# A change to a kernel

A Trainium2 kernel in raw Bass. Each change is traced through the code before it is run; then its result is given, and at the end why.

## The inputs

The reference program's inputs, by name, type and shape:

~~~text
x: float32 [16, 128, 256]
itok_B_0_6: int32 [16]
L0_cond_W: float32 [256, 256]
L0_cond_A: float32 [8, 16, 256]
L0_cond_Bm: float32 [8, 256, 16]
L0_cond_scalings: float32 [8]
L0_ffn_gate_w: float32 [32, 256]
L0_ffn_Wg: float32 [32, 256, 96]
L0_ffn_Wu: float32 [32, 256, 96]
L0_ffn_Wd: float32 [32, 96, 256]
L0_ffn_cWg: float32 [16, 256, 128]
L0_ffn_cWu: float32 [16, 256, 128]
L0_ffn_cWd: float32 [16, 128, 256]
~~~

## The kernel

This version passes the check below.

~~~python
from contextlib import ExitStack
import concourse.bass as bass
from concourse import mybir
F32 = mybir.dt.float32
F32R = mybir.dt.float32r
F16 = mybir.dt.float16
BF16 = mybir.dt.bfloat16
I32 = mybir.dt.int32
U32 = mybir.dt.uint32
ALU = mybir.AluOpType
ACT = mybir.ActivationFunctionType
PE_ENGINE = mybir.EngineType.PE
ACT_ENGINE = mybir.EngineType.Activation
AX_X = mybir.AxisListType.X
P = 128
TOP_K = 4
SMALL_SCALE = 0.05
UNROLL = 4
SIGMOID_FLOOR = -87.4
def moe_kernel(nc, x_blocks, x_rows, adapter_index, cond_w, cond_a, cond_b, scalings, gate,
               large_up, small_up, large_down, small_down, cond_rank, out):
    GROUPS, _, KC, _ = x_blocks.shape
    BLOCKS = GROUPS * UNROLL
    D = KC * P
    TOKENS = BLOCKS * P
    EXPERTS = gate.shape[2]
    CHUNKS = small_down.shape[1]
    INTER = large_down.shape[0]
    CINTER = small_down.shape[0]
    HID = INTER + CINTER
    RANK = cond_rank
    ADAPTERS = P // RANK
    TILES = (TOKENS * TOP_K + EXPERTS * (P - 1)) // P
    ITERS = -(-TILES // UNROLL)
    SPLIT_FIRST = CHUNKS * 5 // 8
    POOL_SPLITS = SPLIT_FIRST - 4
    LAST = TILES - (ITERS - 1) * UNROLL
    COLUMNS = ITERS * UNROLL
    POOL_HOTS = 3
    RING = 4
    ROW = D + 2 * EXPERTS
    H_RING, H_AHEAD = 2 * UNROLL, UNROLL + 1
    PIECES = 4
    RUN = BLOCKS * D // PIECES
    KEY_STEP = 2 * TOKENS
    FILLER, TAKEN = -1.0, -2.0
    BLOCK_EXPERTS, BLOCK_CHUNKS = EXPERTS // BLOCKS, CHUNKS // BLOCKS
    ROUTE_STEPS = 8
    WEIGH_STEPS = 3
    PLACE_STEPS = 5
    assert KEY_STEP * (EXPERTS + 1) < 1 << 24 and EXPERTS == 2 * CHUNKS and COLUMNS <= P - UNROLL and CINTER == P
    h_dram = nc.dram_tensor("h_rows", [TOKENS + UNROLL * P, ROW], F32).ap()
    y_dram = nc.dram_tensor("y_rows", [TOP_K * TOKENS + UNROLL * P, D], F32).ap()
    with ExitStack() as ctx:
        def sb(name, shape, dt=F32):
            return ctx.enter_context(nc.sbuf_tensor(name, shape, dt))
        def sem(name):
            return ctx.enter_context(nc.semaphore(name))
        bank = [ctx.enter_context(nc.psum_tensor(f"bank{i}", [P, 512], F32)) for i in range(8)]
        with nc.sbuf_tensor("y_back", [P, TOP_K, BLOCKS * D], F32) as y_back:
            pass
        w_large_up = sb("w_large_up", [P, EXPERTS, KC, 2 * INTER])
        w_large_down = sb("w_large_down", [INTER, EXPERTS, D])
        w_small_down = sb("w_small_down", [P, CHUNKS, D])
        with nc.sbuf_tensor("w_small_up", [P, CHUNKS, KC, 2 * CINTER], F32) as w_small_up:
            pass
        w_low = sb("w_low", [P, CHUNKS, KC, 2 * CINTER], F32R)
        with ExitStack() as early:
            def sb_early(name, shape, dt=F32):
                return early.enter_context(nc.sbuf_tensor(name, shape, dt))
            w_cond = sb_early("w_cond", [P, KC, D])
            w_a = sb_early("w_a", [P, KC, P])
            w_b = sb_early("w_b", [P, D])
            w_gate = sb_early("w_gate", [P, KC, EXPERTS])
            iota_row = sb_early("iota_row", [P, P])
            ones = sb_early("ones", [P, P], BF16)
            not_earlier = sb_early("not_earlier", [P, P], BF16)
            reset_b = sb_early("reset_b", [P, EXPERTS, UNROLL])
            index_sb = sb_early("index_sb", [P, BLOCKS], I32)
            scaling_sb = sb_early("scaling_sb", [P, 1])
            index_a = sb_early("index_a", [P, BLOCKS])
            index_b = sb_early("index_b", [P, BLOCKS])
            index_c = sb_early("index_c", [P, BLOCKS])
            adapter_scale = sb_early("adapter_scale", [P, BLOCKS])
            xa = sb_early("xa", [P, UNROLL, P])
            hT = sb_early("hT", [P, KC, UNROLL, P])
            exp_neg = sb_early("exp_neg", [P, UNROLL, EXPERTS])
            shifted = sb_early("shifted", [P, UNROLL, EXPERTS])
            probs = sb_early("probs", [P, UNROLL, EXPERTS])
            picked = sb_early("picked", [P, UNROLL, EXPERTS])
            sums = sb_early("sums", [P, 3, UNROLL])
            chosen_rows = sb_early("chosen_rows", [P, UNROLL, EXPERTS])
            rank = sb_early("rank", [P, UNROLL, EXPERTS])
            row_base = sb_early("row_base", [P, BLOCKS])
            score = sb_early("score", [P, UNROLL, EXPERTS + 8 - TOP_K])
            marked = sb_early("marked", [P, UNROLL, EXPERTS + 8 - TOP_K])
            top8 = sb_early("top8", [P, UNROLL, 8])
            wanted = sb_early("wanted", [P, UNROLL, 8])
            chosen = sb_early("chosen", [P, EXPERTS, UNROLL], BF16)
            chosen_sum = sb_early("chosen_sum", [P, EXPERTS, UNROLL], BF16)
            chosen_before = sb_early("chosen_before", [P, GROUPS + 1, EXPERTS], BF16)
            keyed = sb_early("keyed", [P, UNROLL, EXPERTS])
            group_key = sb_early("group_key", [P, UNROLL, EXPERTS])
            top_key = sb_early("top_key", [P, UNROLL, 8])
            key_int = sb_early("key_int", [P, 2, UNROLL, TOP_K], I32)
        with ExitStack() as late:
            def sb_late(name, shape, dt=F32):
                return late.enter_context(nc.sbuf_tensor(name, shape, dt))
            sb_late("place_of_early", [P, SPLIT_FIRST, KC, 2 * CINTER])
            iota_half = sb_late("iota_half", [P, P], F16)
            empty_value = sb_late("empty_value", [P, COLUMNS])
            zeros = sb_late("zeros", [P, P], F16)
            expert_key = sb_late("expert_key", [P, EXPERTS])
            tiles_int = sb_late("tiles_int", [P, 2, EXPERTS], I32)
            expert_tiles = sb_late("expert_tiles", [P, EXPERTS])
            tile_end = sb_late("tile_end", [P, EXPERTS])
            slot_base = sb_late("slot_base", [P, EXPERTS])
            key = sb_late("key", [P, BLOCKS, EXPERTS])
            key_base = sb_late("key_base", [P, EXPERTS])
            top_slot = sb_late("top_slot", [P, BLOCKS, 8])
            slot_int = sb_late("slot_int", [P, 2, BLOCKS, TOP_K], I32)
            tile_hot = sb_late("tile_hot", [P, RING, TOP_K, COLUMNS], F16)
            past = sb_late("past", [P, EXPERTS])
            empty = sb_late("empty", [P, COLUMNS])
        w_high = sb("w_high", [P, CHUNKS, KC, 2 * CINTER], F32R)
        with nc.sbuf_tensor("xT", [P, GROUPS, KC, UNROLL * P], F32) as xT:
            pass
        x_back = sb("x_back", [P, BLOCKS * D])
        part_index = sb("part_index", [P, 1])
        identity = sb("identity", [P, P])
        reset_e = sb("reset_e", [P, UNROLL, EXPERTS])
        slot_row = sb("slot_row", [P, BLOCKS, TOP_K])
        slot_tile = sb("slot_tile", [P, BLOCKS, TOP_K], F16)
        token_value = sb("token_value", [P, BLOCKS])
        tile_expert = sb("tile_expert", [P, 1])
        expert_table = sb("expert_table", [1, ITERS, 2 * UNROLL], I32)
        scatter_index = sb("scatter_index", [P, UNROLL], I32)
        gather_table = sb("gather_table", [P, COLUMNS], I32)
        with nc.sbuf_tensor("h_sb", [P, H_RING, ROW], F32) as h_sb:
            pass
        h_tile = sb("h_tile", [P, H_RING, ROW])
        spare_zeros = sb("spare_zeros", [P, D + EXPERTS])
        spare_index = sb("spare_index", [P, UNROLL, EXPERTS])
        with nc.sbuf_tensor("row_hot", [P, BLOCKS, TOP_K, P], F16) as row_hot:
            pass
        y_sb = sb("y_sb", [P, UNROLL, D])
        tileT = sb("tileT", [P, 2, KC, P])
        tileT_high = sb("tileT_high", [P, 2, KC, P], F32R)
        tileT_low = sb("tileT_low", [P, 2, KC, P], F32R)
        silu_g = sb("silu_g", [P, 2, HID])
        hidden = sb("hidden", [P, 2, HID])
        hiddenT = sb("hiddenT", [P, 2, 2, P])
        small_loaded = sem("small_loaded")
        weights_loaded = sem("weights_loaded")
        small_down_loaded = sem("small_down_loaded")
        small_up_loaded = sem("small_up_loaded")
        w_high_made = sem("w_high_made")
        low_by_pool = sem("low_by_pool")
        low_by_vector = sem("low_by_vector")
        spare_rows_made = sem("spare_rows_made")
        spare_rows_stored = sem("spare_rows_stored")
        x_rows_loaded = sem("x_rows_loaded")
        rank_step = sem("rank_step")
        pieces_loaded = [[sem(f"pieces_loaded{n}_{k}") for k in range(TOP_K)] for n in range(PIECES)]
        high_made = sem("high_made")
        low_made = sem("low_made")
        iotas_made = sem("iotas_made")
        constants_made = sem("constants_made")
        x_loaded = [sem(f"x_loaded{g}") for g in range(GROUPS)]
        xa_ready = sem("xa_ready")
        xa_scaled = sem("xa_scaled")
        hT_ready = sem("hT_ready")
        hT_copied = sem("hT_copied")
        rows_ready = sem("rows_ready")
        rows_copied = sem("rows_copied")
        weights_put = sem("weights_put")
        h_stored = [sem(f"h_stored{g}") for g in range(GROUPS)]
        logits_ready = sem("logits_ready")
        route_step = sem("route_step")
        clamped_ready = sem("clamped_ready")
        shifted_ready = sem("shifted_ready")
        exp_ready = sem("exp_ready")
        probs_ready = sem("probs_ready")
        probs_read = sem("probs_read")
        chosen_ready = sem("chosen_ready")
        positions_ready = sem("positions_ready")
        positions_read = sem("positions_read")
        place_step = sem("place_step")
        weigh_step = sem("weigh_step")
        rows_placed = sem("rows_placed")
        pool_row_hots = sem("pool_row_hots")
        vector_row_hots = sem("vector_row_hots")
        counts_ready = sem("counts_ready")
        vec = sem("vec")
        tile_hots = sem("tile_hots")
        hots_used = sem("hots_used")
        table_ready = sem("table_ready")
        tile_expert_ready = sem("tile_expert_ready")
        expert_row_ready = sem("expert_row_ready")
        expert_table_ready = sem("expert_table_ready")
        tables_written = sem("tables_written")
        small_down_scaled = sem("small_down_scaled")
        vector_turns = sem("vector_turns")
        gathered = [sem(f"gathered{j}") for j in range(H_RING)]
        tileT_ready = sem("tileT_ready")
        tileT_copied = sem("tileT_copied")
        up_ready = sem("up_ready")
        silu_ready = sem("silu_ready")
        hidden_ready = sem("hidden_ready")
        hiddenT_ready = sem("hiddenT_ready")
        hiddenT_copied = sem("hiddenT_copied")
        down_ready = sem("down_ready")
        down_copied = sem("down_copied")
        index_copied = sem("index_copied")
        scattered = [sem(f"scattered{j}") for j in range(UNROLL)]
        out_ready = sem("out_ready")
        out_stored = sem("out_stored")
        logits = bank[5][:, 0:UNROLL * EXPERTS].rearrange("p (u e) -> p u e", u=UNROLL)
        positions = bank[6][:, 0:EXPERTS * UNROLL].rearrange("p (e u) -> p e u", u=UNROLL)
        def ahead(j, last, before_last):
            left = (LAST if last else UNROLL + LAST if before_last else COLUMNS) - j
            return left > 2
        block = ctx.enter_context(nc.Block())
        @block.sync
        def _(sp):
            def load_x(g):
                sp.dma_start(xT[:, g, :, :], x_blocks[g]).then_inc(x_loaded[g], 16)
            sp.dma_start(w_a[:, :, :], cond_a).then_inc(small_loaded, 16)
            load_x(0)
            sp.dma_start(w_cond[:, :, :], cond_w).then_inc(small_loaded, 16)
            sp.dma_start(index_sb[:, :], adapter_index).then_inc(small_loaded, 16)
            sp.dma_start(scaling_sb[:, :], scalings).then_inc(small_loaded, 16)
            sp.dma_start(w_b[:, :], cond_b).then_inc(small_loaded, 16)
            sp.dma_start(w_gate[:, :, :], gate).then_inc(small_loaded, 16)
            for g in range(1, GROUPS):
                load_x(g)
            sp.dma_start(w_small_up[:, :, :, :], small_up).then_inc(small_up_loaded, 16)
            def store_h(b):
                sp.wait_ge(rows_copied, b + 1)
                sp.wait_ge(weights_put, 2 * (b // UNROLL + 1))
                sp.dma_start(h_dram[b * P:(b + 1) * P, :], h_sb[:, b % H_RING, :]).then_inc(h_stored[b // UNROLL], 16)
            def load_weights(b):
                e = bass.ds(b * BLOCK_EXPERTS, BLOCK_EXPERTS)
                sp.dma_start(w_large_up[:, e], large_up[:, e]).then_inc(weights_loaded, 16)
                c = bass.ds(b * BLOCK_CHUNKS, BLOCK_CHUNKS)
                sp.dma_start(w_small_down[:, c], small_down[:, c]).then_inc(small_down_loaded, 16)
            for g in range(GROUPS):
                for j in range(UNROLL):
                    load_weights(g * UNROLL + j)
                for j in range(UNROLL):
                    store_h(g * UNROLL + j)
            sp.dma_start(w_large_down[:, :, :], large_down).then_inc(weights_loaded, 16)
            sp.wait_ge(spare_rows_made, 3)
            for v in range(UNROLL):
                rows = h_dram[TOKENS + v * P:TOKENS + (v + 1) * P, :]
                sp.dma_start(rows[:, 0:D + EXPERTS], spare_zeros[:, :]).then_inc(spare_rows_stored, 16)
                sp.dma_start(rows[:, D + EXPERTS:], spare_index[:, v, :]).then_inc(spare_rows_stored, 16)
            for n in range(PIECES):
                sp.wait_ge(tileT_ready, (n + 2) * UNROLL)
                sp.dma_start(x_back[:, n * RUN:(n + 1) * RUN], x_rows[:, n * RUN:(n + 1) * RUN])\
                    .then_inc(x_rows_loaded, 16)
            for j in range(UNROLL):
                sp.wait_ge(scattered[j], 16 * (ITERS if j < LAST else ITERS - 1))
            y_view = y_dram[0:TOP_K * TOKENS, :].rearrange("(k p i) d -> k p (i d)", k=TOP_K, p=P)
            out_rows = out.rearrange("b p d -> (b p d)").rearrange("(p r) -> p r", p=P)
            for n in range(PIECES):
                run = slice(n * RUN, (n + 1) * RUN)
                for k in range(TOP_K):
                    sp.dma_start(y_back[:, k, run], y_view[k][:, run]).then_inc(pieces_loaded[n][k], 16)
            for n in range(PIECES):
                run = slice(n * RUN, (n + 1) * RUN)
                sp.wait_ge(out_ready, n + 1)
                sp.dma_start(out_rows[:, run], x_back[:, run]).then_inc(out_stored, 16)
            sp.wait_ge(out_stored, 16 * PIECES)
        @block.gpsimd
        def _(pool):
            pool.iota(part_index[:, :], [[1, 1]], base=0, channel_multiplier=1,
                      allow_small_or_imprecise_dtypes=True).then_inc(iotas_made, 1)
            pool.iota(iota_row[:, :], [[1, P]], base=0, channel_multiplier=0,
                      allow_small_or_imprecise_dtypes=True).then_inc(iotas_made, 1)
            pool.iota(iota_half[:, :], [[1, P]], base=0, channel_multiplier=0,
                      allow_small_or_imprecise_dtypes=True).then_inc(iotas_made, 1)
            pool.iota(token_value[:, :], [[P, BLOCKS]], base=1, channel_multiplier=1,
                      allow_small_or_imprecise_dtypes=True).then_inc(iotas_made, 1)
            pool.iota(row_base[:, :], [[P, BLOCKS]], base=-TOKENS, channel_multiplier=1,
                      allow_small_or_imprecise_dtypes=True).then_inc(iotas_made, 1)
            pool.iota(expert_key[:, :], [[KEY_STEP, EXPERTS]], base=KEY_STEP, channel_multiplier=0,
                      allow_small_or_imprecise_dtypes=True).then_inc(iotas_made, 1)
            pool.iota(empty_value[:, :], [[0, COLUMNS // UNROLL], [P, UNROLL]], base=TOKENS + 1, channel_multiplier=1,
                      allow_small_or_imprecise_dtypes=True).then_inc(iotas_made, 1)
            pool.memset(ones[:, :], 1.0).then_inc(constants_made, 1)
            pool.memset(zeros[:, :], 0.0).then_inc(constants_made, 1)
            pool.memset(reset_e[:, :, 1:EXPERTS], 1.0).then_inc(constants_made, 1)
            pool.memset(reset_e[:, :, 0:1], 0.0).then_inc(constants_made, 1)
            pool.memset(reset_b[:, :, 1:UNROLL], 1.0).then_inc(constants_made, 1)
            pool.memset(reset_b[:, :, 0:1], 0.0).then_inc(constants_made, 1)
            pool.memset(chosen_before[:, 0, :], 0.0).then_inc(constants_made, 1)
            pool.memset(score[:, :, EXPERTS:], FILLER).then_inc(constants_made, 1)
            pool.memset(wanted[:, :, TOP_K:], FILLER).then_inc(constants_made, 1)
            pool.memset(spare_zeros[:, :], 0.0).then_inc(spare_rows_made, 1)
            pool.iota(spare_index[:, :, :], [[P, UNROLL], [0, EXPERTS]], base=TOP_K * TOKENS, channel_multiplier=1,
                      allow_small_or_imprecise_dtypes=True).then_inc(spare_rows_made, 2)
            pool.wait_ge(iotas_made, 7)
            for b in range(BLOCKS):
                pool.wait_ge(rows_placed, b // UNROLL + 1)
                for k in range(TOP_K - POOL_HOTS, TOP_K):
                    ins = pool.tensor_scalar(row_hot[:, b, k, :], iota_half[:, :], slot_row[:, b, k:k + 1],
                                             token_value[:, b:b + 1], ALU.is_equal, ALU.mult)
                ins.then_inc(pool_row_hots, 1)
            def gather(t):
                pool.indirect_dma_start(
                    h_tile[:, t % H_RING, :], None, h_dram[:, :],
                    bass.IndirectOffsetOnAxis(gather_table[:, t:t + 1].bitcast(U32), 0))\
                    .then_inc(gathered[t % H_RING], 16)
            def scatter(t):
                j = t % UNROLL
                pool.indirect_dma_start(
                    y_dram[:, :], bass.IndirectOffsetOnAxis(scatter_index[:, j:j + 1].bitcast(U32), 0),
                    y_sb[:, j, :], None).then_inc(scattered[j], 16)
            for c in range(POOL_SPLITS):
                pool.wait_ge(w_high_made, c + 1)
                pool.tensor_tensor(w_low[:, c], w_small_up[:, c], w_high[:, c].bitcast(F32), ALU.subtract)\
                    .then_inc(low_by_pool, 1)
            pool.wait_ge(tables_written, 1)
            for g in range(GROUPS):
                pool.wait_ge(h_stored[g], 16 * UNROLL)
            pool.wait_ge(spare_rows_stored, 16 * 2 * UNROLL)
            for t in range(H_AHEAD):
                gather(t)
            for t in range(TILES):
                if t + H_AHEAD < TILES:
                    n = t + H_AHEAD
                    if n >= H_RING:
                        pool.wait_ge(tileT_ready, n - H_RING + 1)
                        pool.wait_ge(down_copied, n - H_RING + 1)
                    gather(n)
                pool.wait_ge(index_copied, t + 1)
                pool.wait_ge(down_copied, t + 1)
                scatter(t)
        @block.scalar
        def _(act):
            for g in range(GROUPS):
                for c in range(KC):
                    act.wait_ge(hT_ready, g * KC + c + 1)
                    nc.scalar.activation(hT[:, c, :, :], bank[1 + c][:, :].rearrange("p (u t) -> p u t", u=UNROLL),
                                         ACT.Copy).then_inc(hT_copied, 1)
                for b in range(g * UNROLL, (g + 1) * UNROLL):
                    act.wait_ge(rows_ready, b + 1)
                    if b >= H_RING:
                        act.wait_ge(h_stored[g - 2], 16 * UNROLL)
                    nc.scalar.activation(h_sb[:, b % H_RING, 0:D], bank[3 + b % 2][:, 0:D], ACT.Copy)\
                        .then_inc(rows_copied, 1)
                act.wait_ge(clamped_ready, g + 1)
                nc.scalar.activation(exp_neg[:, :, :], exp_neg[:, :, :], ACT.Exp, scale=-1.0)\
                    .then_inc(exp_ready, 1)
                act.wait_ge(shifted_ready, g + 1)
                if g:
                    act.wait_ge(probs_read, g)
                nc.scalar.activation(probs[:, :, :], shifted[:, :, :], ACT.Exp).then_inc(probs_ready, 1)
            act.wait_ge(small_down_loaded, 16 * BLOCKS)
            nc.scalar.activation(w_small_down[:, :, :], w_small_down[:, :, :], ACT.Copy, scale=SMALL_SCALE)\
                .then_inc(small_down_scaled, 1)
            act.wait_ge(small_up_loaded, 16)
            act.wait_ge(rows_placed, GROUPS)
            act.wait_ge(counts_ready, 1)
            act.wait_ge(weights_put, 2 * GROUPS)
            for c in range(SPLIT_FIRST):
                nc.scalar.activation(w_high[:, c], w_small_up[:, c], ACT.Copy).then_inc(w_high_made, 1)
            act.wait_ge(tables_written, 1)
            act.wait_ge(expert_row_ready, 1)
            for c in range(SPLIT_FIRST, CHUNKS):
                nc.scalar.activation(w_high[:, c], w_small_up[:, c], ACT.Copy).then_inc(w_high_made, 1)
            def load_expert(t):
                _, experts = nc.values_load_multi_w_load_instructions(
                    expert_table[0:1, t // UNROLL, t % UNROLL:t % UNROLL + 1], engines=[ACT_ENGINE],
                    min_val=0, max_val=EXPERTS - 1, skip_runtime_bounds_check_because="the table is clamped to it")
                return experts[0]
            def split_high(t):
                act.wait_ge(tileT_copied, t + 1)
                nc.scalar.activation(tileT_high[:, t % 2, :, :], tileT[:, t % 2, :, :], ACT.Copy)\
                    .then_inc(high_made, 1)
            def silu(t):
                act.wait_ge(up_ready, t + 1)
                if t >= 2:
                    act.wait_ge(hidden_ready, t - 1)
                nc.scalar.activation(silu_g[:, t % 2, :], bank[2 + t % 2][:, 0:HID], ACT.Silu)\
                    .then_inc(silu_ready, 1)
            def copy_index(t, expert):
                act.wait_ge(gathered[t % H_RING], 16 * (t // H_RING + 1))
                if t >= UNROLL:
                    act.wait_ge(scattered[t % UNROLL], 16 * (t // UNROLL))
                nc.scalar.activation(scatter_index[:, t % UNROLL:t % UNROLL + 1],
                                     h_tile[:, t % H_RING, bass.ds(expert + D + EXPERTS, 1)], ACT.Copy)\
                    .then_inc(index_copied, 1)
            def copy_y(t, expert):
                act.wait_ge(down_ready, t + 1)
                nc.scalar.activation(y_sb[:, t % UNROLL, :], bank[6 + t % 2][:, 0:D], ACT.Copy,
                                     scale=h_tile[:, t % H_RING, bass.ds(expert + D, 1)]).then_inc(down_copied, 1)
            act.wait_ge(expert_table_ready, 1)
            split_high(0)
            split_high(1)
            silu(0)
            for t in range(TILES):
                expert = load_expert(t)
                if t + 2 < TILES:
                    split_high(t + 2)
                if t + 1 < TILES:
                    silu(t + 1)
                copy_index(t, expert)
                copy_y(t, expert)
        @block.vector
        def _(dve):
            steps = [0]
            def chain(ins):
                steps[0] += 1
                ins.then_inc(vec, 1)
                dve.wait_ge(vec, steps[0])
            dve.wait_ge(iotas_made, 7)
            dve.tensor_scalar(identity[:, :], iota_row[:, :], part_index[:, 0:1], None, ALU.is_equal)\
                .then_inc(constants_made, 1)
            dve.tensor_scalar(not_earlier[:, :], iota_row[:, :], part_index[:, 0:1], -1.0, ALU.is_le, ALU.mult)\
                .then_inc(constants_made, 1)
            dve.wait_ge(small_loaded, 16 * 6)
            chain(dve.tensor_copy(index_a[:, :], index_sb[:, :]))
            chain(dve.tensor_scalar(index_b[:, :], index_a[:, :], 0.0, float(ADAPTERS), ALU.is_lt, ALU.mult))
            chain(dve.tensor_tensor(index_c[:, :], index_a[:, :], index_b[:, :], ALU.add))
            chain(dve.tensor_scalar(index_a[:, :], index_c[:, :], 0.0, float(ADAPTERS - 1), ALU.max, ALU.min))
            chain(dve.tensor_scalar(index_b[:, :], index_a[:, :], float(-RANK), part_index[:, 0:1],
                                    ALU.mult, ALU.add))
            chain(dve.tensor_scalar(index_c[:, :], index_b[:, :], 0.0, scaling_sb[:, 0:1], ALU.is_ge, ALU.mult))
            chain(dve.tensor_scalar(index_a[:, :], index_b[:, :], float(RANK), None, ALU.is_lt))
            chain(dve.tensor_tensor(adapter_scale[:, :], index_a[:, :], index_c[:, :], ALU.mult))
            def scale_xa(g):
                dve.wait_ge(xa_ready, g + 1)
                dve.tensor_tensor(xa[:, :, :], bank[0][:, :].rearrange("p (u t) -> p u t", u=UNROLL),
                                  adapter_scale[:, bass.ds(g * UNROLL, UNROLL)].unsqueeze(2)
                                  .broadcast_to([P, UNROLL, P]), ALU.mult).then_inc(xa_scaled, 1)
            def over_e(ap):
                return ap.unsqueeze(2).broadcast_to([P, UNROLL, EXPERTS])
            def flat(ap):
                return ap.rearrange("p a b -> p (a b)")
            def route(g):
                done = [0]
                def link(ins):
                    done[0] += 1
                    ins.then_inc(route_step, 1)
                    dve.wait_ge(route_step, g * ROUTE_STEPS + done[0])
                dve.wait_ge(logits_ready, g + 1)
                dve.tensor_scalar(exp_neg[:, :, :], logits, SIGMOID_FLOOR, None, ALU.max).then_inc(clamped_ready, 1)
                link(dve.tensor_reduce(sums[:, 0, :], logits, axis=AX_X, op=ALU.max))
                if g:
                    dve.wait_ge(probs_ready, g)
                dve.tensor_tensor(shifted[:, :, :], logits, over_e(sums[:, 0, :]), ALU.subtract)\
                    .then_inc(shifted_ready, 1)
                dve.wait_ge(exp_ready, g + 1)
                link(dve.tensor_scalar(exp_neg[:, :, :], exp_neg[:, :, :], 1.0, None, ALU.add))
                link(dve.reciprocal(score[:, :, 0:EXPERTS], exp_neg[:, :, :]))
                dve.sem_inc(vector_turns, 1)
                for j in range(UNROLL):
                    last = dve.max(top8[:, j, :], score[:, j, 0:EXPERTS])
                link(last)
                link(dve.tensor_copy(wanted[:, :, 0:TOP_K], top8[:, :, 0:TOP_K]))
                dve.sem_inc(vector_turns, 1)
                for j in range(UNROLL):
                    last = dve.match_replace(marked[:, j, :], wanted[:, j, :], score[:, j, :], TAKEN)
                link(last)
                dve.tensor_scalar(chosen_rows[:, :, :], marked[:, :, 0:EXPERTS], TAKEN, None, ALU.is_equal)
                link(dve.tensor_scalar(chosen[:, :, :].rearrange("p e u -> p u e"), marked[:, :, 0:EXPERTS],
                                       TAKEN, None, ALU.is_equal))
                link(dve.tensor_tensor_scan(flat(chosen_sum[:, :, :]), flat(reset_b[:, :, :]),
                                            flat(chosen[:, :, :]), 0.0, ALU.mult, ALU.add))
                dve.tensor_tensor(chosen_before[:, bass.ds(g + 1, 1), :].rearrange("p o e -> p (o e)"),
                                  chosen_before[:, bass.ds(g, 1), :].rearrange("p o e -> p (o e)"),
                                  chosen_sum[:, :, UNROLL - 1], ALU.add).then_inc(chosen_ready, 1)
                assert done[0] == ROUTE_STEPS
            def weigh(g):
                done = [0]
                def link(ins):
                    done[0] += 1
                    ins.then_inc(weigh_step, 1)
                    dve.wait_ge(weigh_step, g * WEIGH_STEPS + done[0])
                dve.wait_ge(probs_ready, g + 1)
                link(dve.tensor_tensor(picked[:, :, :], probs[:, :, :], chosen_rows[:, :, :], ALU.mult))
                dve.sem_inc(probs_read, 1)
                link(dve.tensor_reduce(sums[:, 1, :], picked[:, :, :], axis=AX_X, op=ALU.add))
                link(dve.reciprocal(sums[:, 2, :], sums[:, 1, :]))
                if g >= 2:
                    dve.wait_ge(h_stored[g - 2], 16 * UNROLL)
                half = g % 2 * UNROLL
                ins = dve.tensor_tensor_scan(flat(rank[:, :, :]), flat(reset_e[:, :, :]), flat(chosen_rows[:, :, :]),
                                             0.0, ALU.mult, ALU.add)
                ins.then_inc(rank_step, 1)
                dve.wait_ge(rank_step, g + 1)
                dve.scalar_tensor_tensor(h_sb[:, half:half + UNROLL, D + EXPERTS:ROW], rank[:, :, :], float(TOKENS),
                                         over_e(row_base[:, g * UNROLL:(g + 1) * UNROLL]), ALU.mult, ALU.add)\
                    .then_inc(weights_put, 1)
                dve.tensor_tensor(h_sb[:, half:half + UNROLL, D:D + EXPERTS], picked[:, :, :],
                                  over_e(sums[:, 2, :]), ALU.mult).then_inc(weights_put, 1)
                assert done[0] == WEIGH_STEPS
            def place(g):
                done = [0]
                def link(ins):
                    done[0] += 1
                    ins.then_inc(place_step, 1)
                    dve.wait_ge(place_step, g * PLACE_STEPS + done[0])
                blocks = bass.ds(g * UNROLL, UNROLL)
                dve.wait_ge(positions_ready, g + 1)
                ins = dve.tensor_tensor(keyed[:, :, :], positions.rearrange("p e u -> p u e"),
                                        expert_key[:, :].unsqueeze(1).broadcast_to([P, UNROLL, EXPERTS]), ALU.add)
                link(ins)
                link(dve.tensor_tensor(group_key[:, :, :], chosen_rows[:, :, :], keyed[:, :, :], ALU.mult))
                dve.sem_inc(positions_read, 1)
                for j in range(UNROLL):
                    last = dve.max(top_key[:, j, :], group_key[:, j, :])
                dve.tensor_copy(key[:, blocks, :], group_key[:, :, :])
                link(last)
                link(dve.tensor_copy(key_int[:, 0, :, :], top_key[:, :, 0:TOP_K]))
                link(dve.tensor_scalar(key_int[:, 1, :, :], key_int[:, 0, :, :], P - 1, None, ALU.bitwise_and))
                dve.tensor_copy(slot_row[:, blocks, :], key_int[:, 1, :, :]).then_inc(rows_placed, 1)
                assert done[0] == PLACE_STEPS
                dve.wait_ge(rows_placed, g + 1)
                for j in range(UNROLL):
                    b = bass.ds(g * UNROLL + j, 1)
                    for k in range(TOP_K - POOL_HOTS):
                        ins = dve.tensor_scalar(row_hot[:, b, k, :].rearrange("p o t -> p (o t)"), iota_half[:, :],
                                                slot_row[:, b, k:k + 1].rearrange("p o k -> p (o k)"),
                                                token_value[:, b], ALU.is_equal, ALU.mult)
                    ins.then_inc(vector_row_hots, 1)
            scale_xa(0)
            for g in range(GROUPS):
                if g + 1 < GROUPS:
                    scale_xa(g + 1)
                route(g)
                place(g)
                weigh(g)
            counts = bank[7][:, 0:EXPERTS]
            dve.wait_ge(counts_ready, 1)
            chain(dve.tensor_scalar(tiles_int[:, 0, :], counts, float(P - 1), None, ALU.add))
            chain(dve.tensor_scalar(tiles_int[:, 1, :], tiles_int[:, 0, :], 7, None, ALU.arith_shift_right))
            chain(dve.tensor_copy(expert_tiles[:, :], tiles_int[:, 1, :]))
            chain(dve.tensor_tensor_scan(tile_end[:, :], reset_e[:, 0, 1:2].broadcast_to([P, EXPERTS]),
                                         expert_tiles[:, :], 0.0, ALU.mult, ALU.add))
            chain(dve.tensor_tensor(slot_base[:, :], tile_end[:, :], expert_tiles[:, :], ALU.subtract))
            chain(dve.scalar_tensor_tensor(key_base[:, :], slot_base[:, :], float(P), expert_key[:, :],
                                           ALU.mult, ALU.subtract))
            chain(dve.tensor_tensor(key[:, :, :], key[:, :, :],
                                    key_base[:, :].unsqueeze(1).broadcast_to([P, BLOCKS, EXPERTS]), ALU.add))
            for b in range(BLOCKS):
                last = dve.max(top_slot[:, b, :], key[:, b, :])
            chain(last)
            chain(dve.tensor_copy(slot_int[:, 0, :, :], top_slot[:, :, 0:TOP_K]))
            chain(dve.tensor_scalar(slot_int[:, 1, :, :], slot_int[:, 0, :, :], 7, None, ALU.arith_shift_right))
            chain(dve.tensor_copy(slot_tile[:, :, :], slot_int[:, 1, :, :]))
            def make_tile_hots(r, first=False):
                for s in range(RING):
                    b = bass.ds(r * RING + s, 1)
                    if not first:
                        dve.wait_ge(hots_used, (r - 1) * RING + s + 1)
                    dve.tensor_tensor(tile_hot[:, s, :, :],
                                      iota_half[:, 0:COLUMNS].unsqueeze(1).broadcast_to([P, TOP_K, COLUMNS]),
                                      slot_tile[:, b, :].rearrange("p o k -> p (o k)").unsqueeze(2)
                                      .broadcast_to([P, TOP_K, COLUMNS]), ALU.is_equal).then_inc(tile_hots, 1)
            make_tile_hots(0, first=True)
            with dve.Fori(1, BLOCKS // RING) as r:
                make_tile_hots(r)
            chain(dve.tensor_scalar(past[:, :], tile_end[:, :], part_index[:, 0:1], None, ALU.is_le))
            chain(dve.tensor_reduce(tile_expert[:, :], past[:, :], axis=AX_X, op=ALU.add))
            dve.tensor_scalar(tile_expert[:, :], tile_expert[:, :], float(EXPERTS - 1), None, ALU.min)\
                .then_inc(tile_expert_ready, 1)
            def make_low(c):
                dve.wait_ge(w_high_made, c + 1)
                dve.tensor_tensor(w_low[:, c], w_small_up[:, c], w_high[:, c].bitcast(F32), ALU.subtract)\
                    .then_inc(low_by_vector, 1)
            for c in range(POOL_SPLITS, SPLIT_FIRST):
                make_low(c)
            dve.wait_ge(expert_row_ready, 1)
            row = bank[1][0:1, 0:COLUMNS + UNROLL].rearrange("p (i u) -> p i u", u=UNROLL)
            dve.tensor_copy(expert_table[0:1, :, 0:UNROLL], row[:, 0:ITERS, :])
            dve.tensor_copy(expert_table[0:1, :, UNROLL:UNROLL + 1], row[:, 1:ITERS + 1, 0:1])\
                .then_inc(expert_table_ready, 1)
            dve.wait_ge(table_ready, 1)
            table = bank[0][:, 0:COLUMNS]
            chain(dve.scalar_tensor_tensor(empty[:, :], table, 0.0, empty_value[:, :], ALU.is_equal, ALU.mult))
            dve.scalar_tensor_tensor(gather_table[:, :], table, -1.0, empty[:, :], ALU.add, ALU.add)\
                .then_inc(tables_written, 1)
            for c in range(SPLIT_FIRST, CHUNKS):
                make_low(c)
            def split_low(t, j):
                dve.wait_ge(high_made, t + 1)
                dve.tensor_tensor(tileT_low[:, j % 2, :, :], tileT[:, j % 2, :, :],
                                  tileT_high[:, j % 2, :, :].bitcast(F32), ALU.subtract).then_inc(low_made, 1)
            def copy_tileT(t, j, first=False):
                dve.wait_ge(tileT_ready, t + 1)
                if not first:
                    dve.wait_ge(up_ready, t - 1)
                dve.tensor_copy(tileT[:, j % 2, :, :], bank[j % 2][:, 0:D].rearrange("p (c t) -> p c t", c=KC))\
                    .then_inc(tileT_copied, 1)
            def multiply(t, j, first=False):
                dve.wait_ge(silu_ready, t + 1)
                if not first:
                    dve.wait_ge(hiddenT_ready, t - 1)
                dve.tensor_tensor(hidden[:, j % 2, :], silu_g[:, j % 2, :], bank[2 + j % 2][:, HID:2 * HID],
                                  ALU.mult).then_inc(hidden_ready, 1)
            def copy_hiddenT(t, j, first=False):
                dve.wait_ge(hiddenT_ready, t + 1)
                if not first:
                    dve.wait_ge(down_ready, t - 1)
                dve.tensor_copy(hiddenT[0:INTER, j % 2, 0, :], bank[4 + j % 2][0:INTER, 0:P])
                dve.tensor_copy(hiddenT[:, j % 2, 1, :], bank[4 + j % 2][:, P:2 * P]).then_inc(hiddenT_copied, 1)
            def iteration(i, first=False, last=False, before_last=False):
                for j in range(LAST if last else UNROLL):
                    t = i * UNROLL + j
                    copy_hiddenT(t, j, first=first and j < 2)
                    if ahead(j, last, before_last):
                        copy_tileT(t + 2, j + 2)
                        split_low(t + 2, j + 2)
                    if not (last and j == LAST - 1):
                        multiply(t + 1, j + 1, first=first and j == 0)
            copy_tileT(0, 0, first=True)
            split_low(0, 0)
            copy_tileT(1, 1, first=True)
            split_low(1, 1)
            multiply(0, 0, first=True)
            iteration(0, first=True)
            with dve.Fori(1, ITERS - 2) as i:
                iteration(i)
            iteration(ITERS - 2, before_last=True)
            iteration(ITERS - 1, last=True)
            dve.wait_ge(x_rows_loaded, 16 * PIECES)
            for n in range(PIECES):
                run = slice(n * RUN, (n + 1) * RUN)
                for k in range(TOP_K):
                    dve.wait_ge(pieces_loaded[n][k], 16)
                    ins = dve.tensor_tensor(x_back[:, run], x_back[:, run], y_back[:, k, run], ALU.add)
                    if k < TOP_K - 1:
                        chain(ins)
                ins.then_inc(out_ready, 1)
        @block.tensor
        def _(pe):
            pe.wait_ge(small_loaded, 16 * 6)
            pe.wait_ge(constants_made, 11)
            def project_a(g):
                for c in range(KC):
                    last = pe.matmul(bank[0][:, :], w_a[:, c, :],
                                     xT[:, bass.ds(g, 1), c, :].rearrange("p o t -> p (o t)"),
                                     start=c == 0, stop=c == KC - 1)
                last.then_inc(xa_ready, 1)
            def dense(g):
                if g:
                    pe.wait_ge(hT_copied, KC * g)
                for o in range(KC):
                    for c in range(KC):
                        pe.matmul(bank[1 + o][:, :], w_cond[:, c, o * P:(o + 1) * P],
                                  xT[:, bass.ds(g, 1), c, :].rearrange("p o t -> p (o t)"),
                                  start=c == 0, stop=False)
            def project_b(g):
                pe.wait_ge(xa_scaled, g + 1)
                for o in range(KC):
                    pe.matmul(bank[1 + o][:, :], w_b[:, o * P:(o + 1) * P],
                              xa[:, :, :].rearrange("p u t -> p (u t)"), start=False, stop=True)\
                        .then_inc(hT_ready, 1)
            def finish_group(g, first=False):
                pe.wait_ge(hT_copied, KC * (g + 1))
                for j in range(UNROLL):
                    if j >= 2:
                        pe.wait_ge(rows_copied, g * UNROLL + j - 1)
                    elif not first:
                        pe.wait_ge(rows_copied, g * UNROLL + j - 1)
                    for c in range(KC):
                        last = pe.transpose(bank[3 + j % 2][:, c * P:(c + 1) * P], hT[:, c, j, :], identity[:, :])
                    last.then_inc(rows_ready, 1)
                    if j == 0 and not first:
                        pe.wait_ge(shifted_ready, g)
                    for c in range(KC):
                        last = pe.matmul(bank[5][:, j * EXPERTS:(j + 1) * EXPERTS], hT[:, c, j, :],
                                         w_gate[:, c, :], start=c == 0, stop=c == KC - 1)
                last.then_inc(logits_ready, 1)
            def place(g):
                pe.wait_ge(chosen_ready, g + 1)
                if g:
                    pe.wait_ge(positions_read, g)
                pe.matmul(positions, ones[:, :],
                          chosen_before[:, g, :].unsqueeze(2).broadcast_to([P, EXPERTS, UNROLL]),
                          start=True, stop=False)
                pe.matmul(positions, ones[:, :], chosen_sum[:, :, :], start=False, stop=False)
                pe.matmul(positions, not_earlier[:, :], chosen[:, :, :], start=False, stop=True)\
                    .then_inc(positions_ready, 1)
            pe.wait_ge(x_loaded[0], 16)
            project_a(0)
            dense(0)
            project_b(0)
            for g in range(1, GROUPS):
                pe.wait_ge(x_loaded[g], 16)
                project_a(g)
                if g >= 2:
                    place(g - 2)
                finish_group(g - 1, first=g == 1)
                dense(g)
                project_b(g)
            place(GROUPS - 2)
            finish_group(GROUPS - 1)
            place(GROUPS - 1)
            pe.matmul(bank[7][:, 0:EXPERTS], ones[:, :], chosen_before[:, GROUPS, :], start=True, stop=True)\
                .then_inc(counts_ready, 1)
            table = bank[0][:, 0:COLUMNS]
            pe.matmul(table, zeros[:, :], zeros[:, 0:COLUMNS], start=True, stop=False)
            with pe.Fori(0, BLOCKS // RING) as r:
                pe.wait_ge(pool_row_hots, (r + 1) * RING)
                pe.wait_ge(vector_row_hots, (r + 1) * RING)
                for s in range(RING):
                    b = r * RING + s
                    pe.wait_ge(tile_hots, b + 1)
                    for k in range(TOP_K):
                        last = pe.matmul(table, row_hot[:, bass.ds(b, 1), k, :].rearrange("p o t -> p (o t)"),
                                         tile_hot[:, s, k, :], start=False, stop=False)
                    last.then_inc(hots_used, 1)
            pe.matmul(table, zeros[:, :], zeros[:, 0:COLUMNS], start=False, stop=True).then_inc(table_ready, 1)
            pe.wait_ge(tile_expert_ready, 1)
            pe.matmul(bank[1][0:1, 0:COLUMNS + UNROLL], tile_expert[:, 0:1], identity[:, 0:COLUMNS + UNROLL], start=True, stop=True)\
                .then_inc(expert_row_ready, 1)
            def transpose_tile(t):
                j = t % H_RING
                pe.wait_ge(gathered[j], (t // H_RING + 1) * 16)
                for c in range(KC):
                    last = pe.transpose(bank[t % 2][:, c * P:(c + 1) * P], h_tile[:, j, c * P:(c + 1) * P],
                                        identity[:, :])
                last.then_inc(tileT_ready, 1)
            def load_expert(t):
                _, experts = nc.values_load_multi_w_load_instructions(
                    expert_table[0:1, t // UNROLL, t % UNROLL:t % UNROLL + 1], engines=[PE_ENGINE],
                    min_val=0, max_val=EXPERTS - 1, skip_runtime_bounds_check_because="the table is clamped to it")
                return experts[0], experts[0] // 2
            def up(c, t, expert):
                e, chunk = expert
                j = t % 2
                halves = bank[2 + j][:, 0:2 * HID].rearrange("p (h i) -> p h i", h=2)
                pe.matmul(halves[:, :, 0:INTER], tileT[:, j, c, :],
                          w_large_up[:, bass.ds(e, 1), c, :].rearrange("p o (h i) -> p (o h) i", h=2),
                          start=c == 0, stop=False, skip_group_check=True)
                if c == 0:
                    pe.wait_ge(high_made, t + 1)
                small = [(tileT_high, w_high, c), (tileT_high, w_low, c)]
                if c == KC - 1:
                    small += [(tileT_low, w_high, part) for part in range(KC)]
                for n, (rows, w, part) in enumerate(small):
                    if rows is tileT_low and part == 0:
                        pe.wait_ge(low_made, t + 1)
                    last = pe.matmul(halves[:, :, INTER:HID], rows[:, j, part, :],
                                     w[:, bass.ds(chunk, 1), part, :].rearrange("p o (h i) -> p (o h) i", h=2),
                                     start=False, stop=c == KC - 1 and n == len(small) - 1,
                                     skip_group_check=True)
                return last
            def transpose_hidden(t):
                j = t % 2
                pe.wait_ge(hidden_ready, t + 1)
                pe.transpose(bank[4 + j][0:INTER, 0:P], hidden[:, j, 0:INTER], identity[:, :])
                pe.transpose(bank[4 + j][:, P:2 * P], hidden[:, j, INTER:HID], identity[:, :])\
                    .then_inc(hiddenT_ready, 1)
            def down(t, expert):
                e, chunk = expert
                j = t % 2
                pe.wait_ge(hiddenT_copied, t + 1)
                if t >= 2:
                    pe.wait_ge(down_copied, t - 1)
                pe.matmul(bank[6 + j][:, 0:D], hiddenT[0:INTER, j, 0, :],
                          w_large_down[:, bass.ds(e, 1), :].rearrange("p o d -> p (o d)"), start=True, stop=False)
                pe.matmul(bank[6 + j][:, 0:D], hiddenT[:, j, 1, :],
                          w_small_down[:, bass.ds(chunk, 1), :].rearrange("p o d -> p (o d)"),
                          start=False, stop=True).then_inc(down_ready, 1)
            pe.wait_ge(expert_table_ready, 1)
            now, coming = load_expert(0), load_expert(1)
            pe.wait_ge(small_down_scaled, 1)
            pe.wait_ge(weights_loaded, 16 * (BLOCKS + 1))
            pe.wait_ge(tables_written, 1)
            transpose_tile(0)
            transpose_tile(1)
            pe.wait_ge(low_by_pool, POOL_SPLITS)
            pe.wait_ge(low_by_vector, CHUNKS - POOL_SPLITS)
            pe.wait_ge(tileT_copied, 1)
            up(0, 0, now)
            up(1, 0, now).then_inc(up_ready, 1)
            for t in range(TILES):
                after = load_expert(t + 2) if t + 2 < TILES else None
                if t + 1 < TILES:
                    pe.wait_ge(tileT_copied, t + 2)
                    up(0, t + 1, coming)
                transpose_hidden(t)
                if t + 2 < TILES:
                    transpose_tile(t + 2)
                if t + 1 < TILES:
                    up(1, t + 1, coming).then_inc(up_ready, 1)
                down(t, now)
                now, coming = coming, after
def layout(x, itok, W, A, Bm, scalings, gate_w, Wg, Wu, Wd, cWg, cWu, cWd):
    import numpy as np
    blocks, rows, d = x.shape
    kc = d // P
    experts, rank = A.shape[0], A.shape[1]
    def split_rows(w):
        return w.reshape(kc, P, w.shape[-1]).transpose(1, 0, 2)
    def up(g, u):
        w = np.concatenate([g, u], axis=2)
        return w.reshape(w.shape[0], kc, P, w.shape[2]).transpose(2, 0, 1, 3)
    arrays = {
        "x_blocks": x.reshape(blocks // UNROLL, UNROLL * rows, kc, P).transpose(0, 3, 2, 1),
        "x_rows": x.reshape(P, blocks * d),
        "adapter_index": np.broadcast_to(itok[None, :], (P, blocks)),
        "cond_w": split_rows(W.T),
        "cond_a": split_rows(A.reshape(experts * rank, d).T),
        "cond_b": Bm.transpose(0, 2, 1).reshape(experts * rank, d),
        "scalings": np.repeat(scalings, rank)[:, None],
        "gate": split_rows(gate_w.T),
        "large_up": up(Wg, Wu),
        "small_up": up(cWg, cWu),
        "large_down": Wd.transpose(1, 0, 2),
        "small_down": cWd.transpose(1, 0, 2),
    }
    return {k: np.ascontiguousarray(v) for k, v in arrays.items()}
def kernel(x, itok_B_0_6, L0_cond_W, L0_cond_A, L0_cond_Bm, L0_cond_scalings, L0_ffn_gate_w, L0_ffn_Wg,
           L0_ffn_Wu, L0_ffn_Wd, L0_ffn_cWg, L0_ffn_cWu, L0_ffn_cWd):
    import concourse.bacc as bacc
    import numpy as np
    from concourse.bass_utils import run_bass_kernel_spmd
    nc = bacc.Bacc("TRN2", target_bir_lowering=False, num_devices=1)
    given = (x, itok_B_0_6, L0_cond_W, L0_cond_A, L0_cond_Bm, L0_cond_scalings, L0_ffn_gate_w, L0_ffn_Wg,
             L0_ffn_Wu, L0_ffn_Wd, L0_ffn_cWg, L0_ffn_cWu, L0_ffn_cWd)
    arrays = layout(*(np.asarray(a) for a in given))
    tensors = {name: nc.dram_tensor(name, a.shape, mybir.dt.from_np(a.dtype), kind="ExternalInput").ap()
               for name, a in arrays.items()}
    out = nc.dram_tensor("out", x.shape, F32, kind="ExternalOutput").ap()
    moe_kernel(nc, out=out, cond_rank=L0_cond_A.shape[1], **tensors)
    result = run_bass_kernel_spmd(nc, [arrays], core_ids=[0])
    return result.results[0]["out"]
~~~

## The check

Each version is built for the chip and then run in the instruction-level simulator with its race detector on. The run must end, and the outputs must be finite and agree with the reference within bounds. A version can fail by a data race, a semaphore race, a deadlock, NaN or inf, wrong values, a read of memory that it has not written, or a refusal by the build. The simulator fills memory that was never written with NaN and refuses most reads of bytes that still belong to an earlier tile.

## Change 1, to the kernel above

~~~diff
--- before.py
+++ after.py
@@ -376,9 +376,9 @@
                     min_val=0, max_val=EXPERTS - 1, skip_runtime_bounds_check_because="the table is clamped to it")
                 return experts[0]
             def split_high(t):
-                act.wait_ge(tileT_copied, t + 1)
-                nc.scalar.activation(tileT_high[:, t % 2, :, :], tileT[:, t % 2, :, :], ACT.Copy)\
-                    .then_inc(high_made, 1)
+                act.wait_ge(tileT_ready, t + 1)
+                nc.scalar.activation(tileT_high[:, t % 2, :, :], bank[t % 2][:, 0:D].rearrange("p (c t) -> p c t", c=KC),
+                                     ACT.Copy).then_inc(high_made, 1)
             def silu(t):
                 act.wait_ge(up_ready, t + 1)
                 if t >= 2:
~~~

### Trace

1. One hunk, in `split_high(t)` on ScalarE.
   - The wait changes from `tileT_copied >= t + 1` to `tileT_ready >= t + 1`.
   - The source changes from SBUF `tileT[:, t % 2]` to PSUM `bank[t % 2][:, 0:D]`, viewed as `p c t`.
   - The output `tileT_high[:, t % 2]` and the increment of `high_made` stay.

2. Operand and values. The new source is `bank[t % 2][:, 0:D]` in fp32. VectorE's `copy_tileT` uses the same rearrange, which gives [P, KC, P] and matches the output. ScalarE may read PSUM, and the output is in SBUF as F32R as before. The bytes are those copied into `tileT`, so the high part has the same value. `transpose_tile(t)` writes the bank, and its last transpose increments `tileT_ready`, so the read finds written data. Legal.

3. Can PE overwrite the bank before ScalarE reads it? For t=0, bank 0 is next written by `transpose_tile(2)` in loop trip 0. Before it PE runs `up(0, 1)`, which holds `pe.wait_ge(high_made, t + 1)`, here `high_made >= 2`. Both early ScalarE reads are then complete. On a middle trip, t=10, `transpose_tile(12)` follows `up(0, 11)`, which waits for `high_made >= 12`, covering the read of tile 10. The last transpose, of tile TILES-1, has no successor in its bank. VectorE's own read is covered by `pe.wait_ge(tileT_copied, t + 2)`. Closed.

4. Earlier users of banks 0 and 1: the table is in bank 0 and the expert row in bank 1. PE waits for `tables_written` before `transpose_tile(0)`, and VectorE reads both rows before making that increment. `tileT_ready >= 1` therefore comes after those reads. Closed.

5. Can `tileT_high` be overwritten too soon? `split_high(t + 2)` reuses the slot of tile t. In trip t ScalarE has already run `silu(t)`, with `act.wait_ge(up_ready, t + 1)`. For t=0 that is `up_ready >= 1`, made by the last matmul of `up(1, 0)`. That matmul comes after `pe.wait_ge(low_made, t + 1)`, so VectorE's `split_low(0)` has read the slot as well. The same holds at t=10 with `up_ready >= 11`. Dropping the old wait costs nothing here.

6. Who else leaned on the removed wait? VectorE runs `copy_tileT(0, 0, first=True)` and then `split_low(0, 0)`. The first writes `tileT[:, 0]` and increments `tileT_copied`. The second waits only on `dve.wait_ge(high_made, t + 1)`, then reads `tileT[:, j % 2]` and `tileT_high`. Before the change the chain was copy complete, `tileT_copied` = 1, ScalarE split, `high_made` = 1, subtract. After it, `high_made` = 1 follows from `tileT_ready` = 1 alone, and nothing in it depends on the copy.

7. Does VectorE's queue order close that? The Trainium skill's VectorE page says that the DRAIN does not make a same-engine read-after-write safe, and reports a stale tail when no semaphore stands between writer and reader. Here a wait does stand between, but on an event that may have happened already. VectorE never waits on `tileT_copied`. Elsewhere this kernel orders such pairs with `chain` and `link`. The write of `tileT[:, 0]` and its read by the subtraction are therefore unordered. The pair repeats for tile 1, for `copy_tileT(t + 2, j + 2)` with `split_low(t + 2, j + 2)` in every Fori trip, and up to tile TILES-1.

8. Two engines on one bank. After `tileT_ready >= 1`, VectorE's copy and ScalarE's activation both read bank 0, all 128 partitions, columns 0:D. Neither waits for the other. The skill's PSUM page has reads against reads on one bank and quadrant raising a collision. ScalarE may reach tile 0 late or early; no semaphore keeps the two apart. That is a second unordered access, of the bank-conflict kind.

9. PE readers of `tileT`: `up(0, t)` comes after `pe.wait_ge(tileT_copied, ...)` in the start-up and in the loop. The second start-up call, `up(1, 0)`, follows that wait too. Those reads stay ordered.

10. Deadlock and counts. `split_high` now waits on an earlier event than before, so no cycle appears. `high_made` still gets one increment per tile, from ScalarE only. No semaphore race.

11. Weighing. The missing order between the VectorE write and read of `tileT` is structural and appears at tile 0. The ScalarE and VectorE reads of one bank are unordered at the same place. Both are data races in the check's terms, and a race detector would be expected to stop before any stale value reached an output.

Verdict before the run: it fails with a data race (chance of passing: 4 in 100).

### Result

The version failed with a data race.

~~~text
PsumBankConflict: PSUM bank conflict (core 0): Activation READ(bank0) and the earlier DVE READ(bank0) both use PSUM bank 0, partitions 0-31, and nothing orders them: the earlier instruction is DVE instruction #226 and engine Activation is only synchronized with DVE instructions through #219.
Prior Instruction I-4123 : DVE TensorCopy wait:S[tileT_ready]>=1 out=[dt.float32@tileT_set:[[512, 128], [1, 256]]] in=[dt.float32@bank0_set:[[512, 128], [1, 256]]]  update:S[tileT_copied]++1
Current Instruction I-1330 : ACT Activation wait:S[tileT_ready]>=1 out=[dt.float32r@tileT_high_set:[[512, 128], [1, 256]]] in=[dt.float32@bank0_set:[[512, 128], [1, 256]], 0, 1, 0] func=ActivationFunctionType.Copy  update:S[high_made]++1
~~~

## Trying a fix

Step 8 found it: DVE #226, the copy behind `tileT_copied`, and the Activation read of bank0 behind `high_made` both wait only on `tileT_ready`>=1. Steps 6 and 7 name the second gap, on `tileT`. `copy_tileT` must follow the activation, and `split_low` its own engine's copy.

~~~diff
--- before.py
+++ after.py
@@ -587,9 +587,9 @@
                 make_low(c)
             def split_low(t, j):
-                dve.wait_ge(high_made, t + 1)
+                dve.wait_ge(tileT_copied, t + 1)
                 dve.tensor_tensor(tileT_low[:, j % 2, :, :], tileT[:, j % 2, :, :],
                                   tileT_high[:, j % 2, :, :].bitcast(F32), ALU.subtract).then_inc(low_made, 1)
             def copy_tileT(t, j, first=False):
-                dve.wait_ge(tileT_ready, t + 1)
+                dve.wait_ge(high_made, t + 1)
                 if not first:
                     dve.wait_ge(up_ready, t - 1)
~~~

`high_made >= t + 1` comes after ScalarE's bank read and, through it, after the transposes; `tileT_copied >= t + 1` then gives the subtraction both inputs. No cycle is added: VectorE already had to wait for that `high_made` before its next work, and ScalarE reaches it without tile t's copy. Counts stay the same. The remaining risk is whether the detector carries the order from PE through ScalarE to VectorE, which looks small. Chance of passing: 92 in 100.

The patched version passed the check.

The pass confirms that ordering copy after split removes the reported conflict. Both replaced waits ran together, so the pass does not prove the `split_low` one alone; the patched version was not run on a chip. It cures the fault and keeps ScalarE's PSUM read and early wait. It gives up the copy's independence of the split: PE's `tileT_copied` waits now include it. Waiting for `tileT_copied` in `split_high` would also mend both pairs.

## Why change 1 failed

The deciding rule is in the Trainium skill's PSUM page: two engines may not use one bank and quadrant at once, reads against reads included. Before the change ScalarE waited for `tileT_copied` and read SBUF `tileT`, so it left the bank alone, and its `high_made` carried the copy's completion to `split_low`.

On a chip. The PSUM page measured ScalarE-read with VectorE-read on one bank and quadrant raising `PSUM_COLLISION` on 20 of 20 executes, mostly with wrong data for the readers. This kernel on a chip: not run.

The trace in hindsight. Step 8 decided it: its pair is the reported one. Steps 6 and 7 found a second fault that the message does not mention, and no run reported it alone; the patched version orders that pair with a wait for `tileT_copied` in `split_low`. Of the two faults that step 11 weighs, the failing run stopped at the bank conflict. Step 10 was not tested on the failing version, which stopped earlier. The patched version keeps ScalarE's early wait and ended without deadlock or semaphore race, though with two of VectorE's waits changed.

To carry over. When a consumer is moved from an SBUF copy back to the PSUM bank and its wait to the bank's producer, check whether the engine making the copy reads that bank unordered with it, and which later same-engine reads relied on the old wait through the consumer's own semaphore.
